# Two cross-attention layers with a feature-wise FFN and mixture of experts

A Trainium2 kernel in raw Bass, and a series of changes to it. Each change is traced through the code, then its result is given.

The kernel keeps 32 sequences in SBUF as G = 8 groups of four, in `x_all` and `ctxT_all`, and runs one instruction stream per engine. In the first layer `ab_step` overlaps attention on group `i + 1` with the feed-forward part of group `i`; a second attention layer and eight gated experts follow. SP loads the context one group at a time into `ctx_raw`, and PE turns it, ACT copies it to `ctxA` and Pool keeps it in `ctxT_all`. Pool also loads each expert's weights into the staging buffers `w1_raw` and `w2_raw` and splits them into high and low parts. Semaphores written by hand order the engines, and `start` adds LEAD = 2 at the outset to each one listed in `SIGNALS`.

## The inputs

The reference program's inputs, by name, type and shape:

~~~text
x: float32 [32, 128, 128]
ctx_1024: float32 [32, 128, 128]
L0_xattn_Wq: float32 [128, 128]
L0_xattn_bq: float32 [128]
L0_xattn_Wk: float32 [128, 128]
L0_xattn_bk: float32 [128]
L0_xattn_Wv: float32 [128, 128]
L0_xattn_bv: float32 [128]
L0_xattn_Wo: float32 [128, 128]
L0_xattn_bo: float32 [128]
L0_ffn_Win: float32 [128, 64]
L0_ffn_bin_: float32 [64]
L0_ffn_W1: float32 [64, 16]
L0_ffn_b1: float32 [64, 16]
L0_ffn_W2: float32 [64, 16]
L0_ffn_b2: float32 [64]
L0_ffn_Wout: float32 [64, 128]
L0_ffn_bout: float32 [128]
L1_xattn_ln_gamma: float32 [128]
L1_xattn_ln_beta: float32 [128]
L1_xattn_w_q: float32 [128, 1024]
L1_xattn_w_kv: float32 [128, 2048]
L1_xattn_w_out: float32 [1024, 128]
L1_xattn_b_out: float32 [128]
L1_xattn_gate: float32 [1]
L1_ffn_Wg: float32 [128, 8]
L1_ffn_bg: float32 [8]
L1_ffn_W1: float32 [8, 128, 512]
L1_ffn_b1: float32 [8, 512]
L1_ffn_W2: float32 [8, 512, 128]
L1_ffn_b2: float32 [8, 128]
~~~

## The kernel

This version passes the check below. Parts that the changes do not touch are left out, as marked.

~~~python
from contextlib import ExitStack
import concourse.bass as bass
from concourse import mybir
F32 = mybir.dt.float32
F32R = mybir.dt.float32r
F16 = mybir.dt.float16
I32 = mybir.dt.int32
U32 = mybir.dt.uint32
ALU = mybir.AluOpType
ACT = mybir.ActivationFunctionType
AX_X = mybir.AxisListType.X
P = 128
B = 32
J = 4
G = B // J
N = J * P
TOPK = 32
BLANK = -3.0e38
M, INNER = 64, 16
HT = M * INNER // P
HEADS, DH = 16, 64
QUADS = HEADS // 4 * J
E, HID = 8, 512
HC = HID // P
LN_EPS = 1e-5
GATE_EPS = 1e-12
LEAD = 2
A_PH, B_PH, C_PH = range(3)
W2SCALE = 256
C_NORM, D_NORM = 2 * G, 3 * G
class Own:
    def __init__(self, eng, sem, gone_by):
        self.eng, self.sem, self.gone_by = eng, sem, gone_by
        self.base, self.n, self.i, self.per, self.first = 0, 0, 0, 0, 0
    def loop(self, i, first, per):
        self.base += self.n
        self.i, self.first, self.per, self.n = i, first, per, 0
    def end_loop(self, rounds):
        assert self.n == self.per, f"{self.n} marks in a round, {self.per} said"
        self.base += rounds * self.per
        self.i, self.per, self.first, self.n = 0, 0, 0, 0
    def did(self, ins):
        ins.then_inc(self.sem, 1)
        self.n += 1
    def after(self):
        self.eng.wait_ge(self.sem, self.i * self.per + (self.base - self.first * self.per + self.n))
    def after_apart(self):
        self.after()
        self.eng.sem_inc(self.gone_by, 1)
def build(nc, t, out):
    with ExitStack() as ctx:
        def sb(name, shape, dt=F32):
            return ctx.enter_context(nc.sbuf_tensor(name, shape, dt))
        def sem(name):
            return ctx.enter_context(nc.semaphore(name))
        x_all = sb("x_all", [P, G, N])
        ctxT_all = sb("ctxT_all", [P, G, N])
        ctx_raw = sb("ctx_raw", [P, N])
# ... lines 59 to 138 left out
        gm = sb("gm", [P, 2, J, E])
        gnext = sb("gnext", [P, J, E])
        gw = sb("gw", [P, J, E])
        gT = ctx_raw[0:E, :]
        acc = c32
        zb = vp[:, :, :].rearrange("p j n -> p (j n)").rearrange("p (k n) -> p k n", n=N)
        w1_raw = c32
        w2_raw = sb("w2_raw", [P, HC, P])
        vflat = vp[:, :, :].rearrange("p j n -> p (j n)")
        wq_raw = vflat[:, 0:1024]
        wkv_raw = vflat[:, 1024:3072]
        wo_raw = vflat[:, 3072:4096].rearrange("p (a n) -> p a n", n=P)
        qflat = qp[:, :, :].rearrange("p h n -> p (h n)")
        wT = [qflat[:, 1024 * k:1024 * (k + 1)].rearrange("p (a n) -> p a n", n=P) for k in range(3)]
        w1b = qflat[:, 3072:4096]
        wz32 = w2hi[:, :, :].rearrange("p a n -> p (a n)").bitcast(F32)[:, 0:1024]
        woutrep = w2lo[:, :, :].rearrange("p a n -> p (a n)").bitcast(F32)[:, 0:1024].rearrange("p (k n) -> p k n", n=P)
        ps = ctx.enter_context(nc.psum_tensor("ps", [P, 8, N], F32))
        ld_w0 = sem("ld_w0")
        ld_rows = sem("ld_rows")
        ld_small = sem("ld_small")
        ld_w = sem("ld_w")
        ld_wo = sem("ld_wo")
        ld_e = sem("ld_e")
        e_split = sem("e_split")
        ctx_kept = sem("ctx_kept")
        xb_ok = sem("xb_ok")
        ld_x = [sem(f"ld_x{k}") for k in range(3)]
        ld_ctx = sem("ld_ctx")
        ident_ok = sem("ident_ok")
        pool_own = sem("pool_own")
        pool_own2 = sem("pool_own2")
        dve_own = sem("dve_own")
        act_own = sem("act_own")
        gone_by = sem("gone_by")
        set_pe = sem("set_pe")
        set_act = sem("set_act")
        set_dve = sem("set_dve")
        xn_ok = sem("xn_ok")
        xn_turned = sem("xn_turned")
        x32_ok = sem("x32_ok")
        xsplit_ok = sem("xsplit_ok")
        ctx_turned = sem("ctx_turned")
        ctxA_ok = sem("ctxA_ok")
        x_done = [sem(f"x_done{p}") for p in range(3)]
        a_q, a_k, a_v, a_s, a_t, a_o = map(sem, ("a_q", "a_k", "a_v", "a_s", "a_t", "a_o"))
        a_qe, a_ke, a_ve, a_se, a_te = map(sem, ("a_qe", "a_ke", "a_ve", "a_se", "a_te"))
        a_first = sem("a_first")
        a_exp = sem("a_exp")
        a_p = sem("a_p")
        b_z, b_r, b_o = map(sem, ("b_z", "b_r", "b_o"))
        c_fed, c_qe, c_ve, c_s, c_max = map(sem, ("c_fed", "c_qe", "c_ve", "c_s", "c_max"))
        c_exp, c_norm, c_t, c_te, c_pv = map(sem, ("c_exp", "c_norm", "c_t", "c_te", "c_pv"))
        c_csplit, c_c32 = sem("c_csplit"), sem("c_c32")
        d_lg, d_lgs, d_ex, d_gate, d_gt, d_gte, d_b2, d_init = map(
            sem, ("d_lg", "d_lgs", "d_ex", "d_gate", "d_gt", "d_gte", "d_b2", "d_init"))
        d_hi = sem("d_hi")
        d_h = sem("d_h")
        d_l1, d_g, d_l2, d_comb, d_store = map(sem, ("d_l1", "d_g", "d_l2", "d_comb", "d_store"))
        SIGNALS = {
            "pe": (xn_turned, ctx_turned, a_q, a_k, a_v, a_s, a_t, a_o, b_z, b_o, c_fed, c_s, c_t, c_pv,
                   d_lg, d_gt, d_b2, d_l1, d_l2),
            "act": (x32_ok, ctxA_ok, a_qe, a_ke, a_ve, a_se, a_te, a_exp, b_r, c_qe, c_exp, c_te, d_ex, d_g, d_gte,
                    d_hi),
            "dve": (xn_ok, xsplit_ok, a_first, a_p, c_ve, c_max, c_norm, c_csplit, d_lgs, d_gate,
                    d_init, d_comb, d_h, *x_done),
            "pool": (pool_own2, c_c32, e_split, ctx_kept, xb_ok),
        }
        def start(eng, who):
            for s in SIGNALS[who]:
                eng.sem_inc(s, LEAD)
        NW0, NROWS, NSMALL, NLW, NWO = 4, 14, 10, 3, P // INNER
        def grp(a, i):
            return a[:, bass.ds(i, 1), :].rearrange("p a n -> p (a n)")
        def blk(a, j):
            return a[:, P * j:P * (j + 1)]
        def bank(b):
            return ps[:, b, :]
        def groups(eng, step):
            with eng.Fori(0, G - 1) as i:
                step(i, False)
            step(G - 1, True)
        FEEDS = []
        for s in range(QUADS):
            if s // 4 % 2 == 0:
                FEEDS += [("q", s, 0), ("q", s, 1)]
            FEEDS += [("v", s, 0)]
        NF = len(FEEDS)
        def q_before(f):
            return sum(kind == "q" for kind, _, _ in FEEDS[:f])
        SETUP_BANKS = (0, 1, 2)
        def four_heads(w, s):
            return w[:, :].rearrange("p (g a o n) -> p g a o n", g=2, a=4, o=2)[:, s % 4 // 2, :, s % 2, :]
        Z_BANKS = (0, 1, 4)
        TURN = 7
        block = ctx.enter_context(nc.Block())
        @block.sync
        def _(sp):
            sp.sem_inc(d_store, 16 * LEAD)
            x_v = t["x"].rearrange("(g j) t d -> t g j d", j=J)
            c_v = t["ctx_1024"].rearrange("(g j) t d -> t g j d", j=J)
            def load_ctx(i):
                if not isinstance(i, int):
                    sp.wait_ge(ctx_turned, LEAD + i)
                    sp.sem_inc(gone_by, 1)
                sp.dma_start(ctx_raw[:, :].rearrange("p (j d) -> p j d", j=J),
                             c_v[:, bass.ds(i, 1), :, :].rearrange("t a j d -> t (a j) d")).then_inc(ld_ctx, 16)
            sp.dma_start(x_all[:, 0, :].rearrange("p (j d) -> p j d", j=J), x_v[:, 0, :, :]).then_inc(ld_x[0], 16)
            for k, name in enumerate(("L0_xattn_Wq", "L0_xattn_Wk", "L0_xattn_Wv", "L0_xattn_Wo")):
                sp.dma_start(w0raw[:, k, :], t[name]).then_inc(ld_w0, 16)
            load_ctx(0)
            def row(a):
                return a.rearrange("(a n) -> a n", a=1)
            for r, name in enumerate(("L0_xattn_bq", "L0_xattn_bk", "L1_xattn_ln_gamma", "L1_xattn_ln_beta",
                                      "L0_xattn_bv")):
                sp.dma_start(vrows[r:r + 1, :], row(t[name])).then_inc(ld_rows, 16)
            sp.dma_start(vrows[5:6, 0:M], row(t["L0_ffn_b2"])).then_inc(ld_rows, 16)
            sp.dma_start(vrows[5:6, M:P], row(t["L0_ffn_b2"])).then_inc(ld_rows, 16)
            for r in (6, 7):
                sp.dma_start(vrows[r:r + 1, :], row(t["L0_xattn_bq"])).then_inc(ld_rows, 16)
            flat = "(k q) h -> k (q h)"
            sp.dma_start(w1row[:, :], t["L0_ffn_W1"].rearrange(flat, k=HT)).then_inc(ld_rows, 16)
            sp.dma_start(b1row[:, :], t["L0_ffn_b1"].rearrange(flat, k=HT)).then_inc(ld_rows, 16)
            sp.dma_start(w2row[:, :], t["L0_ffn_W2"].rearrange(flat, k=HT)).then_inc(ld_rows, 16)
            sp.dma_start(binrow[:, 0:M // HT], t["L0_ffn_bin_"].rearrange("(k q) -> k q", k=HT)).then_inc(ld_rows, 16)
            sp.dma_start(moe_b1row[:, :], t["L1_ffn_b1"].rearrange("e (c p) -> (e c) p", p=P)).then_inc(ld_rows, 16)
            sp.dma_start(wq_raw, t["L1_xattn_w_q"]).then_inc(ld_w, 16)
            sp.dma_start(wkv_raw, t["L1_xattn_w_kv"]).then_inc(ld_w, 16)
            sp.dma_start(wo_raw, t["L1_xattn_w_out"].rearrange("(a p) n -> p a n", p=P)).then_inc(ld_w, 16)
            sp.dma_start(x_all[:, 1, :].rearrange("p (j d) -> p j d", j=J), x_v[:, 1, :, :]).then_inc(ld_x[1], 16)
            wo4 = t["L0_ffn_Wout"].rearrange("(k q) n -> q k n", k=HT)
            for q in range(P // INNER):
                sp.dma_start(woutrep[INNER * q:INNER * (q + 1), :, :],
                             wo4[q:q + 1, :, :].to_broadcast([INNER, HT, P])).then_inc(ld_wo, 16)
            sp.dma_start(x_all[:, 2:G, :].rearrange("p g (j d) -> p g j d", j=J), x_v[:, 2:G, :, :]).then_inc(ld_x[2], 16)
            with sp.Fori(1, G) as i:
                sp.wait_ge(ld_ctx, 16 * i)
                sp.sem_inc(gone_by, 1)
                load_ctx(i)
            out_v = out.rearrange("(g j) t d -> t g j d", j=J)
            with sp.Fori(0, G) as i:
                sp.wait_ge(d_comb, LEAD + E * i + E)
                sp.sem_inc(gone_by, 1)
                sp.dma_start(out_v[:, bass.ds(i, 1), :, :].rearrange("t a j d -> t (a j) d"),
                             acc[:, :].rearrange("p (j d) -> p j d", j=J)).then_inc(d_store, 16)
            sp.wait_ge(d_store, 16 * LEAD + 16 * G)
        @block.gpsimd
        def _(pool):
            start(pool, "pool")
            pool.memset(ident[:, :], 0.0).then_inc(pool_own, 1)
            pool.iota(iota_i[:, :], pattern=[[1, E]], base=0, channel_multiplier=0).then_inc(pool_own, 1)
            pool.wait_ge(pool_own, 2)
            pool.affine_select(out=ident[:, :], in_=ident[:, :], compare_op=ALU.not_equal, fill=1.0, base=0,
                               pattern=[[-1, P]], channel_multiplier=1).then_inc(ident_ok, 1)
            pool.tensor_copy(iota[:, :], iota_i[:, :]).then_inc(ident_ok, 1)
            def row(a):
                return a.rearrange("(a n) -> a n", a=1)
            for r, name in enumerate(("L0_xattn_bo", "L0_ffn_bout", "L1_xattn_b_out")):
                pool.dma_start(bo_in[:, r, :], row(t[name]).to_broadcast([P, P])).then_inc(ld_small, 16)
            pool.dma_start(gate[:, :], row(t["L1_xattn_gate"]).to_broadcast([P, 1])).then_inc(ld_small, 16)
            pool.dma_start(win[:, :], t["L0_ffn_Win"]).then_inc(ld_small, 16)
            pool.dma_start(w1b, row(t["L0_ffn_W1"].rearrange("m h -> (m h)")).to_broadcast([P, M * INNER])).then_inc(ld_small, 16)
            pool.dma_start(wout0[:, :], t["L0_ffn_Wout"]).then_inc(ld_small, 16)
            pool.dma_start(bg[:, :], row(t["L1_ffn_bg"]).to_broadcast([P, E])).then_inc(ld_small, 16)
            pool.dma_start(wg[:, :], t["L1_ffn_Wg"]).then_inc(ld_small, 16)
            pool.dma_start(b2e[:, :], t["L1_ffn_b2"]).then_inc(ld_small, 16)
            def add_bias(i, count, bias):
                pool.wait_ge(xn_ok, LEAD + count)
                x = grp(x_all, i).rearrange("p (j d) -> p j d", j=J)
                pool.tensor_tensor(x, x, bias[:, :].unsqueeze(1).to_broadcast([P, J, P]), ALU.add).then_inc(xb_ok, 1)
            def keep_ctx(i):
                pool.wait_ge(ctxA_ok, LEAD + i + 1)
                pool.tensor_copy(grp(ctxT_all, i), ctxA).then_inc(ctx_kept, 1)
            def load_expert(e):
                pool.wait_ge(e_split, LEAD + e)
                pool.wait_ge(pool_own2, LEAD + e)
                pool.sem_inc(gone_by, 1)
                pool.dma_start(w1_raw[:, :].unsqueeze(1),
                               t["L1_ffn_W1"].rearrange("e p h -> p e h")[:, bass.ds(e, 1), :]).then_inc(ld_e, 16)
                pool.dma_start(w2_raw[:, :, :],
                               t["L1_ffn_W2"].rearrange("e (c p) n -> p e c n", p=P)[:, bass.ds(e, 1), :, :]
                               .rearrange("p a c n -> p (a c) n")).then_inc(ld_e, 16)
            def split_expert(e):
                pool.wait_ge(ld_e, 32 * e + 32)
                w = w1hi[:, :].rearrange("p (e h) -> p e h", e=E)[:, bass.ds(e, 1), :]
                l = w1lo[:, :].rearrange("p (e h) -> p e h", e=E)[:, bass.ds(e, 1), :]
                w2 = w2hi[:, :, :].rearrange("p (e c) n -> p e (c n)", e=E)[:, bass.ds(e, 1), :]
                l2 = w2lo[:, :, :].rearrange("p (e c) n -> p e (c n)", e=E)[:, bass.ds(e, 1), :]
                raw, raw2 = w1_raw[:, :].unsqueeze(1), w2_raw[:, :, :].rearrange("p c n -> p (c n)").unsqueeze(1)
                pool.tensor_copy(w, raw).then_inc(pool_own, 1)
                pool.tensor_scalar(raw2, raw2, float(W2SCALE), None, ALU.mult).then_inc(pool_own, 1)
                pool.wait_ge(pool_own, 3 * e + 4)
                pool.tensor_copy(w2, raw2).then_inc(pool_own, 1)
                pool.tensor_tensor(l, raw, w.bitcast(F32), ALU.subtract).then_inc(pool_own2, 1)
                pool.wait_ge(pool_own, 3 * e + 5)
                pool.tensor_tensor(l2, raw2, w2, ALU.subtract).then_inc(e_split, 1)
            def a_step(g):
                keep_ctx(g + 1)
                add_bias(g + 1, 2 * g + 2, boA)
                if isinstance(g, int):
                    pool.wait_ge(set_dve, 13)
                add_bias(g, 2 * g + 3, boB)
            load_expert(0)
            keep_ctx(0)
            pool.wait_ge(set_dve, 3)
            add_bias(0, 1, boA)
            a_step(0)
            with pool.Fori(0, G - 2) as i:
                a_step(i + 1)
                split_expert(i)
                load_expert(i + 1)
            add_bias(G - 1, 2 * G, boB)
            split_expert(E - 2)
            load_expert(E - 1)
            split_expert(E - 1)
            pool.wait_ge(ctx_kept, LEAD + G)
            pool.wait_ge(pool_own2, LEAD + E)
            for j in range(J):
                pool.tensor_copy(blk(c32, j), ctxT_all[:, 0, P * j:P * (j + 1)]).then_inc(c_c32, 1)
            with pool.Fori(0, G - 1) as i:
                add_bias(i, C_NORM + 1 + i, boC)
                for j in range(J):
                    pool.wait_ge(c_s, LEAD + QUADS * i + 4 * j + 4)
                    pool.tensor_copy(blk(c32, j), blk(grp(ctxT_all, i + 1), j)).then_inc(c_c32, 1)
            add_bias(G - 1, C_NORM + G, boC)
        @block.tensor
        def _(pe):
            start(pe, "pe")
            def turn(dst, src, n=P, mark=None):
                ins = pe.transpose(dst, src, ident[0:n, 0:n])
                if mark is not None:
                    ins.then_inc(mark, 1)
            def split_mm(dst, wh, wl, ah, al, mark=None):
                pe.matmul(dst, wh, ah, start=True, stop=False)
                pe.matmul(dst, wh, al, start=False, stop=False)
                ins = pe.matmul(dst, wl, ah, start=False, stop=True)
                if mark is not None:
                    ins.then_inc(mark, 1)
            def turn_x(n, *free):
                pe.wait_ge(xn_ok, LEAD + n + 1)
                pe.wait_ge(x32_ok, LEAD + n)
                for s, v in free:
                    pe.wait_ge(s, LEAD + v)
                for j in range(J):
                    turn(blk(bank(TURN), j), blk(xn, j), mark=xn_turned if j == J - 1 else None)
            def turn_ctx(i, x_count):
                pe.wait_ge(ld_ctx, 16 * i + 16)
                pe.wait_ge(x32_ok, LEAD + x_count)
                for j in range(J):
                    turn(blk(bank(TURN), j), blk(ctx_raw, j), mark=ctx_turned if j == J - 1 else None)
            def a_key(g):
                pe.wait_ge(a_qe, LEAD + g)
                pe.wait_ge(ctxA_ok, LEAD + g + 1)
                pe.matmul(bank(3), w0T[:, 1, :], ctxA, start=True, stop=True).then_inc(a_k, 1)
            def a_value(g):
                pe.wait_ge(a_ve, LEAD + g)
                pe.wait_ge(ctxA_ok, LEAD + g + 1)
                for j in range(J):
                    ins = pe.matmul(blk(bank(4), j), blk(ctxA, j), wvo[:, :], start=True, stop=True)
                ins.then_inc(a_v, 1)
            def a_query(g, x_count):
                pe.wait_ge(x32_ok, LEAD + x_count)
                pe.wait_ge(a_ke, LEAD + g + 1)
                pe.matmul(bank(3), w0T[:, 0, :], x32[:, :], start=True, stop=True).then_inc(a_q, 1)
            def a_scores(g):
                pe.wait_ge(a_qe, LEAD + g + 1)
                pe.wait_ge(a_se, LEAD + g)
                for j in range(J):
                    ins = pe.matmul(blk(bank(5), j), blk(qA, j), blk(kA, j), start=True, stop=True)
                ins.then_inc(a_s, 1)
            def a_turn(g):
                pe.wait_ge(a_p, LEAD + J * g + J)
                pe.wait_ge(x_done[A_PH], LEAD + J * g)
                for j in range(J):
                    turn(blk(bank(6), j), blk(eA, j), mark=a_t if j == J - 1 else None)
            def a_attend(g):
                pe.wait_ge(a_te, LEAD + g + 1)
                pe.wait_ge(a_ve, LEAD + g + 1)
                for j in range(J):
                    ins = pe.matmul(blk(bank(6), j), blk(ptA, j), blk(vA, j), start=True, stop=True)
                ins.then_inc(a_o, 1)
            def b_hidden(i, v_count):
                pe.wait_ge(xsplit_ok, LEAD + i + 1)
                for k in range(HT):
                    pe.wait_ge(b_r, LEAD + HT * i + max(k - 2, 0))
                    if k == 2:
                        pe.wait_ge(a_ve, LEAD + v_count)
                    w = slice(P * k, P * (k + 1))
                    split_mm(bank(Z_BANKS[k % 3]), wzhi[:, w], wzlo[:, w], xhi[:, :], xlo[:, :], mark=b_z)
# ... lines 428 to 437 left out
            def ab_step(i, more=True):
                g = i + 1
                b_hidden(i, g + 1)
                if more:
                    turn_ctx(g + 1, 2 * g + 1)
                b_out(i, (0,))
                if more:
                    a_key(g + 1)
                a_turn(g)
                b_out(i, (1,))
                a_attend(g)
                if more:
                    a_value(g + 1)
                b_out(i, (2,))
                if more:
                    turn_x(2 * g + 1, (ctxA_ok, g + 2))
                b_out(i, (3,))
                if more:
                    a_query(g + 1, 2 * g + 2)
                    a_scores(g + 1)
                    turn_x(2 * g + 2)
                else:
                    turn_x(2 * g + 1)
# ... lines 461 to 472 left out
            turn(cb[:, B1C:B1C + 32], moe_b1row[:, :], 32)
            pe.wait_ge(set_dve, 1)
            turn(cb[:, CC:CC + 8], crow[:, :], 8, mark=set_pe)
            a_key(0)
            pe.wait_ge(set_act, 2)
            a_value(0)
            a_query(0, 1)
            pe.wait_ge(set_dve, 2)
            pe.wait_ge(ld_small, 16 * NSMALL)
            pe.matmul(blk(bank(2), 1), bcol[:, 0, :], w0T[:, 2, :], start=True, stop=True)
# ... lines 483 to 485 left out
            for k in range(3):
                for half in range(2):
                    s = 2 * k + half
                    b = SETUP_BANKS[s % 3]
                    if s == 2:
                        pe.wait_ge(set_dve, 3)
                    if s >= 3:
                        pe.wait_ge(set_act, s + 1)
# ... lines 494 to 496 left out
            def per_head(s):
                b = SETUP_BANKS[s % 3]
                pe.wait_ge(set_act, min(9, 7 + s))
                if s >= 3:
                    pe.wait_ge(set_dve, 6 + s - 3)
                for a in range(4):
                    h = 8 * (s % 4 // 2) + 2 * a + s % 2
                    r = DH * (h % 2)
                    left, right = (wT[0], wT[1]) if s < 4 else (wT[2], wo_raw)
                    ins = pe.matmul(blk(bank(b), a), left[r:r + DH, h // 2, :], right[r:r + DH, h // 2, :],
                                    start=True, stop=True)
                ins.then_inc(set_pe, 1)
            turn_ctx(1, 1)
            a_key(1)
            a_turn(0)
            a_attend(0)
            a_value(1)
            for s in range(3):
                per_head(s)
            turn_x(1, (ctxA_ok, 2))
            a_query(1, 2)
            a_scores(1)
            for s in range(3, 5):
                per_head(s)
            turn_x(2)
            for s in range(5, 8):
                per_head(s)
            pe.wait_ge(set_dve, 13)
            with pe.Fori(0, G - 2) as i:
                ab_step(i)
            ab_step(G - 2, False)
            b_hidden(G - 1, G)
            b_out(G - 1, (0, 1, 2, 3))
            turn_x(C_NORM)
            def c_step(i, first=False, last=False, tail=False):
                def feed_bank(f):
                    if f < 2:
                        pe.wait_ge(c_ve, LEAD + QUADS * i)
                        pe.wait_ge(c_qe, LEAD + 16 * i)
                    else:
                        kind, s, a = FEEDS[f - 2]
                        if kind == "q":
                            pe.wait_ge(c_qe, LEAD + 16 * i + q_before(f - 2) + 1)
                        else:
                            pe.wait_ge(c_ve, LEAD + QUADS * i + s + 1)
                    return bank(4 + f % 2)
                def feed_q(f):
                    b = feed_bank(f)
                    _, s, a = FEEDS[f]
                    c = slice(0, N // 2) if s < 8 else slice(N // 2, N)
                    for k in range(2):
                        h = 4 * (s % 4) + 2 * a + k
                        w = slice(P * h, P * (h + 1))
                        split_mm(b[:, N // 2 * k:N // 2 * (k + 1)], mhi[:, w], mlo[:, w], xhi[:, c], xlo[:, c],
                                 mark=c_fed if k else None)
                def feed_v(f):
                    b = feed_bank(f)
                    _, s, _ = FEEDS[f]
                    j, q = s // 4, s % 4
                    if q == 0:
                        pe.wait_ge(c_csplit, LEAD + J * i + j + 1)
                    w = slice(N * q, N * (q + 1))
                    split_mm(b, blk(chi, j), blk(clo, j), vohi[:, w], volo[:, w], mark=c_fed)
                def scores(s):
                    j, q = s // 4, s % 4
                    if q == 0:
                        pe.wait_ge(c_c32, LEAD + J * i + j + 1)
                    if j % 2 == 0:
                        pe.wait_ge(c_qe, LEAD + 16 * i + 8 * (j // 2) + 2 * q + 2)
# ... lines 566 to 570 left out
                def turn_p(u):
                    pe.wait_ge(c_norm, LEAD + QUADS * i + u + 1)
                    pe.wait_ge(c_te, LEAD + QUADS * i + (max(u - 1, 0) if first else u - 1))
                    for a in range(4):
                        turn(blk(bank(2 + u % 2), a), blk(pr[:, u % 4, :], a), mark=c_t if a == 3 else None)
# ... lines 576 to 606 left out
            def logits(n):
                pe.wait_ge(x32_ok, LEAD + D_NORM + n + 1)
                for j in range(J):
                    ins = pe.matmul(bank(6)[:, E * j:E * (j + 1)], blk(x32, j), wg[:, :], start=True, stop=True)
                ins.then_inc(d_lg, 1)
# ... lines 612 to 664 left out
        def _(act):
# ... lines 666 to 675 left out
            def empty_ctx(g):
                act.wait_ge(ctx_turned, LEAD + g + 1)
                act.wait_ge(a_v, LEAD + g)
                act.wait_ge(a_k, LEAD + g)
                act.wait_ge(ctx_kept, LEAD + g)
                act.activation(ctxA, bank(TURN), ACT.Copy).then_inc(ctxA_ok, 1)
            def a_key(g):
                act.wait_ge(a_k, LEAD + g + 1)
                act.wait_ge(a_s, LEAD + g)
                act.activation(kA, bank(3), ACT.Identity, bias=cols[:, VC + 1:VC + 2]).then_inc(a_ke, 1)
            def a_value(g):
                act.wait_ge(a_v, LEAD + g + 1)
                act.wait_ge(a_o, LEAD + g)
                act.activation(vA, bank(4), ACT.Copy).then_inc(a_ve, 1)
            def a_query(g):
                act.wait_ge(a_q, LEAD + g + 1)
                act.wait_ge(a_s, LEAD + g)
                act.activation(qA, bank(3), ACT.Identity, bias=cols[:, VC:VC + 1]).then_inc(a_qe, 1)
            def a_scores(g):
                act.wait_ge(a_s, LEAD + g + 1)
                act.wait_ge(a_exp, LEAD + g)
                act.activation(sA, bank(5), ACT.Copy, scale=P ** -0.5).then_inc(a_se, 1)
            def a_exps(g):
                act.wait_ge(a_first, LEAD + g + 1)
                act.wait_ge(a_se, LEAD + g + 1)
                act.wait_ge(a_t, LEAD + g)
                for j in range(J):
                    ins = act.activation(blk(eA, j), blk(sA, j), ACT.Exp, bias=negA[:, j:j + 1])
                ins.then_inc(a_exp, 1)
            def a_turned(g):
                act.wait_ge(a_t, LEAD + g + 1)
                act.wait_ge(a_o, LEAD + g)
                act.activation(ptA, bank(6), ACT.Copy).then_inc(a_te, 1)
            def b_hidden(i, ks):
                act.wait_ge(b_o, LEAD + i)
                for k in ks:
                    act.wait_ge(b_z, LEAD + HT * i + k + 1)
                    act.activation(zb[:, k, :], bank(Z_BANKS[k % 3]), ACT.Relu, bias=cols[:, CC + k:CC + k + 1]).then_inc(b_r, 1)
            def ab_step(i, more=True):
                g = i + 1
                b_hidden(i, range(0, 4))
                a_exps(g)
                b_hidden(i, range(4, HT))
                if more:
                    empty_ctx(g + 1)
                    a_key(g + 1)
                a_turned(g)
                if more:
                    a_value(g + 1)
                    empty_turn(2 * g + 1, False, (xsplit_ok, g))
                    a_query(g + 1)
                    a_scores(g + 1)
                    empty_turn(2 * g + 2, False, (a_q, g + 2), (b_z, HT * i + HT))
                else:
                    empty_turn(2 * g + 1, False, (xsplit_ok, g), (b_z, HT * i + HT))
# ... lines 731 to 749 left out
            def per_head(s):
                act.wait_ge(set_pe, 11 + s)
                src = bank(SETUP_BANKS[s % 3]).rearrange("p (a n) -> p a n", n=P)
                if s < 4:
                    act.activation(four_heads(mhi, s), src, ACT.Copy, scale=-1.0 / 8).then_inc(act_own, 1)
                else:
                    act.activation(four_heads(vohi, s), src, ACT.Copy, scale=tgate[:, 0:1]).then_inc(act_own, 1)
# ... lines 757 to 807 left out
            def gate_exp(n):
                act.wait_ge(d_lgs, LEAD + n + 1)
                act.activation(ge[:, :, :], lg[:, :, :], ACT.Exp).then_inc(d_ex, 1)
# ... lines 811 to 833 left out
        def _(dve):
            start(dve, "dve")
            own = Own(dve, dve_own, gone_by)
            def moments(src):
                dve.sem_inc(gone_by, 1)
                for j in range(J):
                    own.did(dve.bn_stats(stats[:, j, :], blk(src, j)))
# ... lines 841 to 870 left out
            MOMENTS, RSTD, SCALE = 2 * J + 1, 11, J - 1
            NORM = MOMENTS + RSTD + SCALE
            def norm(src, n):
                moments(src)
                rstd()
                scale(src, n)
            def split_x(n):
                dve.wait_ge(x32_ok, LEAD + n + 1)
                own.did(dve.tensor_copy(xhi[:, :], x32[:, :]))
                own.after()
                dve.tensor_tensor(xlo[:, :], x32[:, :], xhi[:, :].bitcast(F32), ALU.subtract).then_inc(xsplit_ok, 1)
            def choose(g):
                dve.wait_ge(a_se, LEAD + g + 1)
                dve.sem_inc(gone_by, 1)
                for r in range(TOPK // 8):
                    src = sA if r == 0 else work
# ... lines 887 to 904 left out
                                             accum_out=sumA[:, j:j + 1]).then_inc(a_p, 1)
                dve.wait_ge(a_p, LEAD + J * g + J)
                own.did(dve.reciprocal(rA[:, :], sumA[:, :]))
            CHOOSE = 8 * J + 1
            def a_update(g, xb_count):
                dve.wait_ge(a_o, LEAD + g + 1)
                dve.wait_ge(xb_ok, LEAD + xb_count)
                own.after()
                for j in range(J):
                    xj = blk(grp(x_all, g), j)
                    dve.scalar_tensor_tensor(xj, blk(bank(6), j), rA[:, j:j + 1], xj, ALU.mult,
                                             ALU.add).then_inc(x_done[A_PH], 1)
            def b_update(i, xb_count):
                dve.wait_ge(b_o, LEAD + i + 1)
                dve.wait_ge(xb_ok, LEAD + xb_count)
                x = grp(x_all, i)
                dve.tensor_tensor(x, x, bank(2), ALU.add).then_inc(x_done[B_PH], 1)
            def ab_step(i, more=True):
                g = i + 1
                choose(g)
                if more:
                    norm(grp(x_all, i + 2), 2 * g + 1)
                a_update(g, 2 * i + 2)
                dve.wait_ge(x_done[A_PH], LEAD + J * g + J)
                norm(grp(x_all, g), 2 * g + 2 if more else 2 * g + 1)
                b_update(i, 2 * i + 3)
                split_x(2 * g + 2 if more else 2 * g + 1)
            dve.wait_ge(ld_x[0], 16)
            norm(x_all[:, 0, :], 0)
            dve.wait_ge(ld_rows, 16 * NROWS)
            own.did(dve.tensor_tensor(crow[:, :].rearrange("k (q h) -> k q h", h=INNER),
                                      w1row[:, :].rearrange("k (q h) -> k q h", h=INNER),
                                      binrow[:, 0:M // HT].unsqueeze(2).to_broadcast([HT, M // HT, INNER]), ALU.mult))
            own.after()
            dve.tensor_tensor(crow[:, :], crow[:, :], b1row[:, :], ALU.add).then_inc(set_dve, 1)
            dve.wait_ge(set_act, 3)
            own.did(dve.tensor_copy(bcol[:, 0, :], cols[:, VC + 4:VC + 5].to_broadcast([P, P])))
            dve.tensor_copy(bcol[0:M, 1, :], cols[0:M, VC + 5:VC + 6].to_broadcast([M, P])).then_inc(set_dve, 1)
            dve.wait_ge(ld_small, 16 * NSMALL)
            dve.wait_ge(set_pe, 4)
            own.did(dve.tensor_tensor(boA[:, :], blk(bank(2), 1), bo_in[:, 0, :], ALU.add))
            own.after()
            dve.tensor_tensor(boB[:, :], blk(bank(2), 2), bo_in[:, 1, :], ALU.add).then_inc(set_dve, 1)
            choose(0)
            own.did(dve.tensor_tensor(wz32.rearrange("p (m h) -> p m h", h=INNER),
                                      w1b.rearrange("p (m h) -> p m h", h=INNER),
                                      win[:, :].unsqueeze(2).to_broadcast([P, M, INNER]), ALU.mult))
            own.after()
            own.did(dve.tensor_copy(wzhi[:, :], wz32))
            own.after()
            dve.tensor_tensor(wzlo[:, :], wz32, wzhi[:, :].bitcast(F32), ALU.subtract).then_inc(set_dve, 1)
            a_update(0, 1)
            def per_head(s):
                dve.wait_ge(act_own, 2 + s)
                src = bank(SETUP_BANKS[s % 3]).rearrange("p (a n) -> p a n", n=P)
                if s < 4:
                    dve.scalar_tensor_tensor(four_heads(mlo, s), src, -1.0 / 8, four_heads(mhi, s).bitcast(F32),
                                             ALU.mult, ALU.subtract).then_inc(set_dve, 1)
                else:
                    dve.scalar_tensor_tensor(four_heads(volo, s), src, tgate[:, 0:1], four_heads(vohi, s).bitcast(F32),
                                             ALU.mult, ALU.subtract).then_inc(set_dve, 1)
            dve.wait_ge(ld_wo, 16 * NWO)
            for k in range(HT):
                ins = dve.tensor_scalar(w2o[:, k, :], woutrep[:, k, :], cols[:, W2C + k:W2C + k + 1], None, ALU.mult)
            ins.then_inc(set_dve, 1)
            dve.wait_ge(ld_x[1], 16)
            norm(x_all[:, 1, :], 1)
            for s in range(3):
                per_head(s)
            dve.wait_ge(x_done[A_PH], LEAD + J)
            norm(x_all[:, 0, :], 2)
            dve.wait_ge(act_own, 1)
            own.did(dve.tensor_scalar(boC[:, :], bo_in[:, 2, :], tgate[:, 0:1], None, ALU.mult))
            for s in range(3, 5):
                per_head(s)
            split_x(2)
            for s in range(5, 8):
                per_head(s)
            dve.wait_ge(ld_x[2], 16)
            with dve.Fori(0, G - 2) as i:
                own.loop(i, 0, CHOOSE + 2 * NORM + 1)
                ab_step(i)
            own.end_loop(G - 2)
            ab_step(G - 2, False)
            def split_ctx(src, j):
                own.did(dve.tensor_copy(blk(chi, j), src))
                own.after()
                dve.tensor_tensor(blk(clo, j), src, blk(chi, j).bitcast(F32), ALU.subtract).then_inc(c_csplit, 1)
            dve.wait_ge(ctx_kept, LEAD + 1)
            for j in range(J):
                split_ctx(ctxT_all[:, 0, P * j:P * (j + 1)], j)
            dve.wait_ge(x_done[B_PH], LEAD + 1)
            moments(x_all[:, 0, :])
            rstd()
            scale(x_all[:, 0, :])
            own.after()
            norm(xn1, C_NORM)
            b_update(G - 1, 2 * G)
            split_x(C_NORM)
            def c_step(i, first=False, last=False, tail=False):
                nxt = None if tail else x_all[:, 0, :] if last else grp(x_all, i + 1)
                for s in range(QUADS, QUADS + 5) if tail else range(QUADS):
                    if s % 4 == 0 and (s >= 8 or not first):
                        j = s // 4 - 2
                        dve.wait_ge(c_pv, LEAD + QUADS * i + 4 * j + 4)
                        if j == 0:
                            dve.wait_ge(xb_ok, LEAD + C_NORM + 1 + i)
                        xj = blk(grp(x_all, i if j >= 0 else i - 1), j % J)
                        dve.tensor_tensor(xj, xj, bank(6)[:, 0:P], ALU.add).then_inc(x_done[C_PH], 1)
                    if s < QUADS:
# ... lines 1015 to 1021 left out
                    if u < QUADS and (u >= 0 or not first):
# ... lines 1023 to 1025 left out
                        pv = pr[:, u % 4, :].rearrange("p (a n) -> p a n", n=P)
                        dve.tensor_tensor(pv, pv, prec[:, u % 4, :].unsqueeze(2).to_broadcast([P, 4, P]),
                                          ALU.mult).then_inc(c_norm, 1)
                    if s == 2 and not last:
# ... lines 1030 to 1069 left out
            def acc_init(i):
                dve.wait_ge(d_b2, LEAD + i + 1)
                dve.wait_ge(d_store, 16 * LEAD + 16 * i)
                dve.tensor_tensor(acc[:, :], grp(x_all, i), bank(6), ALU.add).then_inc(d_init, 1)
                dve.wait_ge(d_init, LEAD + i + 1)
            def bcast(a):
                return a.unsqueeze(2).to_broadcast([P, J, E])
            def gate_logits(n):
                dve.wait_ge(d_lg, LEAD + n + 1)
                own.did(dve.tensor_tensor(lg[:, :, :], bank(6)[:, 0:J * E].rearrange("p (j e) -> p j e", e=E),
                                          bg[:, :].unsqueeze(1).to_broadcast([P, J, E]), ALU.add))
                own.after()
                own.did(dve.tensor_reduce(lmax[:, :], lg[:, :, :], AX_X, ALU.max))
                own.after()
                dve.tensor_tensor(lg[:, :, :], lg[:, :, :], bcast(lmax[:, :]), ALU.subtract).then_inc(d_lgs, 1)
            def gates(n):
# ... lines 1086 to 1100 left out
                for k in range(2):
                    own.did(dve.tensor_tensor(gm[:, k, :, :], iota[:, :].unsqueeze(1).to_broadcast([P, J, E]),
                                              bcast(gif[:, :, k]), ALU.is_equal))
                own.after()
# ... lines 1105 to 1115 left out
            def use_gates(*free):
                own.after()
                for s, v in free:
                    dve.wait_ge(s, LEAD + v)
                dve.tensor_scalar(gw[:, :, :], gnext[:, :, :], 1.0 / W2SCALE, None, ALU.mult).then_inc(d_gate, 1)
            def d_step(i, last):
                dve.wait_ge(d_gate, LEAD + i + 1)
                for s in range(1, E + 3):
# ... lines 1124 to 1138 left out
                    if not last:
                        if s == 1:
                            moments(grp(x_all, i + 1))
                        elif s == 2:
                            rstd()
                            scale(grp(x_all, i + 1), D_NORM + 1 + i)
                        elif s == 6:
                            gate_logits(i + 1)
# ... lines 1147 to 1154 left out
            GATES = 2 + 3 + 2 * J + 1 + 2 + 1 + 1 + 1 + 1 + 1 + 1
# ... lines 1156 to 1160 left out
_INS = ['x', 'ctx_1024', 'L0_xattn_Wq', 'L0_xattn_bq', 'L0_xattn_Wk', 'L0_xattn_bk', 'L0_xattn_Wv', 'L0_xattn_bv',
        'L0_xattn_Wo', 'L0_xattn_bo', 'L0_ffn_Win', 'L0_ffn_bin_', 'L0_ffn_W1', 'L0_ffn_b1', 'L0_ffn_W2',
        'L0_ffn_b2', 'L0_ffn_Wout', 'L0_ffn_bout', 'L1_xattn_ln_gamma', 'L1_xattn_ln_beta', 'L1_xattn_w_q',
        'L1_xattn_w_kv', 'L1_xattn_w_out', 'L1_xattn_b_out', 'L1_xattn_gate', 'L1_ffn_Wg', 'L1_ffn_bg',
        'L1_ffn_W1', 'L1_ffn_b1', 'L1_ffn_W2', 'L1_ffn_b2']
def kernel(**inputs):
    import numpy as np
# ... lines 1168 to 1171 left out
    for name in _INS:
        a = np.ascontiguousarray(inputs[name])
        arrays[f"in_{name}"] = a
        t[name] = nc.dram_tensor(f"in_{name}", a.shape, mybir.dt.from_np(a.dtype), kind="ExternalInput").ap()
    out = nc.dram_tensor("out_0", (B, P, P), F32, kind="ExternalOutput").ap()
# ... lines 1177 to 1180 left out
~~~

## The check

Each version is built for the chip and then run in the instruction-level simulator with its race detector on. The run must end, and the outputs must be finite and agree with the reference within bounds. A version can fail by a data race (a PSUM bank conflict among them), a semaphore race, a deadlock, NaN or inf, wrong values, a read of memory that it has not written, or a refusal by the build. The simulator fills memory that was never written with NaN and refuses most reads of bytes that still belong to an earlier tile.

## Change 1, to the kernel above

~~~diff
--- before.py
+++ after.py
@@ -27,6 +27,7 @@
 LEAD = 2
 A_PH, B_PH, C_PH = range(3)
 W2SCALE = 256
+PSCALE, VSCALE = 1024, 64
 C_NORM, D_NORM = 2 * G, 3 * G
 class Own:
     def __init__(self, eng, sem, gone_by):
@@ -202,7 +203,7 @@
                     d_hi),
             "dve": (xn_ok, xsplit_ok, a_first, a_p, c_ve, c_max, c_norm, c_csplit, d_lgs, d_gate,
                     d_init, d_comb, d_h, *x_done),
-            "pool": (pool_own2, c_c32, e_split, ctx_kept, xb_ok),
+            "pool": (c_c32, e_split, ctx_kept, xb_ok),
         }
         def start(eng, who):
             for s in SIGNALS[who]:
@@ -243,6 +244,16 @@
                     sp.sem_inc(gone_by, 1)
                 sp.dma_start(ctx_raw[:, :].rearrange("p (j d) -> p j d", j=J),
                              c_v[:, bass.ds(i, 1), :, :].rearrange("t a j d -> t (a j) d")).then_inc(ld_ctx, 16)
+            def load_expert(e):
+                sp.wait_ge(e_split, LEAD + e)
+                sp.sem_inc(gone_by, 1)
+                sp.dma_start(w1_raw[:, :].unsqueeze(1),
+                             t["L1_ffn_W1"].rearrange("e p h -> p e h")[:, bass.ds(e, 1), :]).then_inc(ld_e, 16)
+                sp.dma_start(w2_raw[:, :, :],
+                             t["L1_ffn_W2"].rearrange("e (c p) n -> p e c n", p=P)[:, bass.ds(e, 1), :, :]
+                             .rearrange("p a c n -> p (a c) n")).then_inc(ld_e, 16)
+                sp.wait_ge(ld_e, 32 * e + 32)
+                sp.sem_inc(gone_by, 1)
             sp.dma_start(x_all[:, 0, :].rearrange("p (j d) -> p j d", j=J), x_v[:, 0, :, :]).then_inc(ld_x[0], 16)
             for k, name in enumerate(("L0_xattn_Wq", "L0_xattn_Wk", "L0_xattn_Wv", "L0_xattn_Wo")):
                 sp.dma_start(w0raw[:, k, :], t[name]).then_inc(ld_w0, 16)
@@ -275,6 +286,8 @@
                 sp.wait_ge(ld_ctx, 16 * i)
                 sp.sem_inc(gone_by, 1)
                 load_ctx(i)
+                load_expert(i - 1)
+            load_expert(G - 1)
             out_v = out.rearrange("(g j) t d -> t g j d", j=J)
             with sp.Fori(0, G) as i:
                 sp.wait_ge(d_comb, LEAD + E * i + E)
@@ -309,15 +322,6 @@
             def keep_ctx(i):
                 pool.wait_ge(ctxA_ok, LEAD + i + 1)
                 pool.tensor_copy(grp(ctxT_all, i), ctxA).then_inc(ctx_kept, 1)
-            def load_expert(e):
-                pool.wait_ge(e_split, LEAD + e)
-                pool.wait_ge(pool_own2, LEAD + e)
-                pool.sem_inc(gone_by, 1)
-                pool.dma_start(w1_raw[:, :].unsqueeze(1),
-                               t["L1_ffn_W1"].rearrange("e p h -> p e h")[:, bass.ds(e, 1), :]).then_inc(ld_e, 16)
-                pool.dma_start(w2_raw[:, :, :],
-                               t["L1_ffn_W2"].rearrange("e (c p) n -> p e c n", p=P)[:, bass.ds(e, 1), :, :]
-                               .rearrange("p a c n -> p (a c) n")).then_inc(ld_e, 16)
             def split_expert(e):
                 pool.wait_ge(ld_e, 32 * e + 32)
                 w = w1hi[:, :].rearrange("p (e h) -> p e h", e=E)[:, bass.ds(e, 1), :]
@@ -338,7 +342,6 @@
                 if isinstance(g, int):
                     pool.wait_ge(set_dve, 13)
                 add_bias(g, 2 * g + 3, boB)
-            load_expert(0)
             keep_ctx(0)
             pool.wait_ge(set_dve, 3)
             add_bias(0, 1, boA)
@@ -346,13 +349,11 @@
             with pool.Fori(0, G - 2) as i:
                 a_step(i + 1)
                 split_expert(i)
-                load_expert(i + 1)
             add_bias(G - 1, 2 * G, boB)
-            split_expert(E - 2)
-            load_expert(E - 1)
-            split_expert(E - 1)
+            split_expert(G - 2)
+            split_expert(G - 1)
             pool.wait_ge(ctx_kept, LEAD + G)
-            pool.wait_ge(pool_own2, LEAD + E)
+            pool.wait_ge(pool_own2, E)
             for j in range(J):
                 pool.tensor_copy(blk(c32, j), ctxT_all[:, 0, P * j:P * (j + 1)]).then_inc(c_c32, 1)
             with pool.Fori(0, G - 1) as i:
~~~

The change moves the expert weight loads from the gpsimd queue to the sync queue, interleaves them with the context loads, and drops the `pool_own2` wait and its `LEAD` offset. Two things are to be checked: whether `e_split` alone shows that every Pool read of `w1_raw` and `w2_raw` has finished before the next `load_expert`, and whether the waits of `load_ctx`, `load_expert` and `split_expert` can always be met in order.

`split_expert(e)` ends with `pool.tensor_tensor(l2, raw2, w2, ALU.subtract).then_inc(e_split, 1)`. Both reads of `w1_raw` stand earlier on the same queue, though the one into `l` marks only `pool_own2`. The Trainium skill's page "GPSIMD Engine Reference" says that each core starts an instruction after finishing its share of the one before, and that completion needs all eight cores. So `e_split` at LEAD + e + 1 covers every read of both staging buffers. `pool_own2` now starts at 0, and E = 8 splits bring it to the 8 that Pool waits for.

SP's trip n runs `load_ctx(n)`, which needs context n - 1 turned, then `load_expert(n - 1)`, which needs `split_expert(n - 2)`. Pool reaches that split after `a_step(n - 1)`, whose `keep_ctx(n)` and `add_bias` waits need contexts only up to n, already requested in this trip. The split's own weights came in trip n - 1.

After the loop, `load_expert(7)` needs `e_split` at 9, which `split_expert(6)` gives. Every wait depends only on earlier steps.

Verdict: it passes the check.

Result: the version passed the check.

## Change 2, on top of change 1

~~~diff
--- before.py
+++ after.py
@@ -27,7 +27,6 @@
 LEAD = 2
 A_PH, B_PH, C_PH = range(3)
 W2SCALE = 256
-PSCALE, VSCALE = 1024, 64
 C_NORM, D_NORM = 2 * G, 3 * G
 class Own:
     def __init__(self, eng, sem, gone_by):
@@ -322,6 +321,15 @@
             def keep_ctx(i):
                 pool.wait_ge(ctxA_ok, LEAD + i + 1)
                 pool.tensor_copy(grp(ctxT_all, i), ctxA).then_inc(ctx_kept, 1)
+            def load_expert(e):
+                pool.wait_ge(e_split, LEAD + e)
+                pool.wait_ge(pool_own2, LEAD + e)
+                pool.sem_inc(gone_by, 1)
+                pool.dma_start(w1_raw[:, :].unsqueeze(1),
+                               t["L1_ffn_W1"].rearrange("e p h -> p e h")[:, bass.ds(e, 1), :]).then_inc(ld_e, 16)
+                pool.dma_start(w2_raw[:, :, :],
+                               t["L1_ffn_W2"].rearrange("e (c p) n -> p e c n", p=P)[:, bass.ds(e, 1), :, :]
+                               .rearrange("p a c n -> p (a c) n")).then_inc(ld_e, 16)
             def split_expert(e):
                 pool.wait_ge(ld_e, 32 * e + 32)
                 w = w1hi[:, :].rearrange("p (e h) -> p e h", e=E)[:, bass.ds(e, 1), :]
@@ -342,6 +350,7 @@
                 if isinstance(g, int):
                     pool.wait_ge(set_dve, 13)
                 add_bias(g, 2 * g + 3, boB)
+            load_expert(0)
             keep_ctx(0)
             pool.wait_ge(set_dve, 3)
             add_bias(0, 1, boA)
~~~

The change adds a `load_expert` to the gpsimd block and calls it once for expert 0, keeps the sync queue's loads, and removes two unused constants. Two things are to be checked: whether `pool_own2` can reach `LEAD + e` at that call, and whether `ld_e` and the writes to `w1_raw` and `w2_raw` stay matched to one expert at a time with both queues loading.

In the version it starts from, `SIGNALS` lists `(c_c32, e_split, ctx_kept, xb_ok)` for Pool, so `pool_own2` begins at 0 without LEAD. Its increments come one per `split_expert`, on the Pool queue. The new `load_expert(0)` stands ahead of every split and executes `pool.wait_ge(pool_own2, LEAD + e)`, which asks for 2. Pool can only supply that 2 by passing this wait, so it waits for itself.

`keep_ctx(0)` lies behind the wait, so `ctx_kept` stays at 2 and ACT's `empty_ctx(1)` needs 3. `ctxA_ok` stays at 3 and PE's `a_key(1)` needs 4. `a_attend(0)` follows that call, so `a_o` stays at 2 and DVE's `a_update(0, 1)` needs 3. SP gets through its own `load_expert(0)`, then needs `e_split` at 3 for `load_expert(1)` and finds 2.

The second place holds another fault: both queues would load expert 0 unordered, adding 64 to `ld_e` where one expert is worth 32. Pool's wait comes before its two DMAs, so they are never issued and the deadlock is met first.

Verdict: it deadlocks.

Result: the version deadlocked.

~~~text
DeadlockException: Deadlock detected!
simulate(): machine quiescent with 10 timeline(s) still parked — deadlock:
  Core 0: PL waits for an instruction of its own.
  The program has branches, so an instruction said to be still to come may never run.
  Core 0: PL is stuck at I-174 (EventSemaphore, just before kernel.py:328): pool_own2 (Sem115) is 0 and must be >= 2. PL I-249 (TensorTensor, kernel.py:344) would add 1, but comes 29 instructions after this wait, on the same engine; 2 more instructions would add to it.
  Core 0: DVE is stuck at I-5417 (EventSemaphore, just before kernel.py:925): a_o (Sem136) is 2 and must be >= 3. PE I-465 (Matmult, kernel.py:428) would add 1, but comes 10 instructions after I-453, where PE is stuck; 2 more instructions would add to it.
[cut]
~~~

## Change 3, on top of change 1

~~~diff
--- before.py
+++ after.py
@@ -27,7 +27,6 @@
 LEAD = 2
 A_PH, B_PH, C_PH = range(3)
 W2SCALE = 256
-PSCALE, VSCALE = 1024, 64
 C_NORM, D_NORM = 2 * G, 3 * G
 class Own:
     def __init__(self, eng, sem, gone_by):
@@ -164,7 +163,7 @@
         e_split = sem("e_split")
         ctx_kept = sem("ctx_kept")
         xb_ok = sem("xb_ok")
-        ld_x = [sem(f"ld_x{k}") for k in range(3)]
+        ld_x = sem("ld_x")
         ld_ctx = sem("ld_ctx")
         ident_ok = sem("ident_ok")
         pool_own = sem("pool_own")
@@ -254,7 +253,7 @@
                              .rearrange("p a c n -> p (a c) n")).then_inc(ld_e, 16)
                 sp.wait_ge(ld_e, 32 * e + 32)
                 sp.sem_inc(gone_by, 1)
-            sp.dma_start(x_all[:, 0, :].rearrange("p (j d) -> p j d", j=J), x_v[:, 0, :, :]).then_inc(ld_x[0], 16)
+            sp.dma_start(x_all[:, 0, :].rearrange("p (j d) -> p j d", j=J), x_v[:, 0, :, :]).then_inc(ld_x, 16)
             for k, name in enumerate(("L0_xattn_Wq", "L0_xattn_Wk", "L0_xattn_Wv", "L0_xattn_Wo")):
                 sp.dma_start(w0raw[:, k, :], t[name]).then_inc(ld_w0, 16)
             load_ctx(0)
@@ -276,12 +275,12 @@
             sp.dma_start(wq_raw, t["L1_xattn_w_q"]).then_inc(ld_w, 16)
             sp.dma_start(wkv_raw, t["L1_xattn_w_kv"]).then_inc(ld_w, 16)
             sp.dma_start(wo_raw, t["L1_xattn_w_out"].rearrange("(a p) n -> p a n", p=P)).then_inc(ld_w, 16)
-            sp.dma_start(x_all[:, 1, :].rearrange("p (j d) -> p j d", j=J), x_v[:, 1, :, :]).then_inc(ld_x[1], 16)
+            sp.dma_start(x_all[:, 1, :].rearrange("p (j d) -> p j d", j=J), x_v[:, 1, :, :]).then_inc(ld_x, 16)
             wo4 = t["L0_ffn_Wout"].rearrange("(k q) n -> q k n", k=HT)
             for q in range(P // INNER):
                 sp.dma_start(woutrep[INNER * q:INNER * (q + 1), :, :],
                              wo4[q:q + 1, :, :].to_broadcast([INNER, HT, P])).then_inc(ld_wo, 16)
-            sp.dma_start(x_all[:, 2:G, :].rearrange("p g (j d) -> p g j d", j=J), x_v[:, 2:G, :, :]).then_inc(ld_x[2], 16)
+            sp.dma_start(x_all[:, 2:G, :].rearrange("p g (j d) -> p g j d", j=J), x_v[:, 2:G, :, :]).then_inc(ld_x, 16)
             with sp.Fori(1, G) as i:
                 sp.wait_ge(ld_ctx, 16 * i)
                 sp.sem_inc(gone_by, 1)
@@ -522,7 +521,6 @@
             turn_x(2)
             for s in range(5, 8):
                 per_head(s)
-            pe.wait_ge(set_dve, 13)
             with pe.Fori(0, G - 2) as i:
                 ab_step(i)
             ab_step(G - 2, False)
@@ -930,7 +928,7 @@
                 norm(grp(x_all, g), 2 * g + 2 if more else 2 * g + 1)
                 b_update(i, 2 * i + 3)
                 split_x(2 * g + 2 if more else 2 * g + 1)
-            dve.wait_ge(ld_x[0], 16)
+            dve.wait_ge(ld_x, 16)
             norm(x_all[:, 0, :], 0)
             dve.wait_ge(ld_rows, 16 * NROWS)
             own.did(dve.tensor_tensor(crow[:, :].rearrange("k (q h) -> k q h", h=INNER),
@@ -968,7 +966,7 @@
             for k in range(HT):
                 ins = dve.tensor_scalar(w2o[:, k, :], woutrep[:, k, :], cols[:, W2C + k:W2C + k + 1], None, ALU.mult)
             ins.then_inc(set_dve, 1)
-            dve.wait_ge(ld_x[1], 16)
+            dve.wait_ge(ld_x, 32)
             norm(x_all[:, 1, :], 1)
             for s in range(3):
                 per_head(s)
@@ -981,7 +979,7 @@
             split_x(2)
             for s in range(5, 8):
                 per_head(s)
-            dve.wait_ge(ld_x[2], 16)
+            dve.wait_ge(ld_x, 48)
             with dve.Fori(0, G - 2) as i:
                 own.loop(i, 0, CHOOSE + 2 * NORM + 1)
                 ab_step(i)
~~~

The change replaces the three `ld_x` semaphores by one with cumulative waits, removes the tensor block's last setup wait, `pe.wait_ge(set_dve, 13)`, and deletes two unused constants. Two things are to be checked: whether `ld_x` at 16 and 32 proves that the particular `x_all` load has landed, and whether `b_hidden` writes its `Z_BANKS` only after DVE's `per_head` reads of those banks.

SP issues the three `x_all` loads, each with `.then_inc(ld_x, 16)`, and only other DMA starts stand between them. All three can be in flight together. Each spans 128 partitions and so runs on 16 engines, each adding 1 when its share lands. The Trainium skill's page "DMA: Bandwidth & Descriptors" warns that early completions of a later DMA on a shared semaphore can fill an earlier one's count. `dve.wait_ge(ld_x, 16)` can pass on 15 increments from group 0 and one from group 1, and `norm(x_all[:, 0, :], 0)` then reads bytes that have not landed. Nothing orders the second load's rise from 16 to 32 after that wait: a semaphore race. The wait for 32 is open to the third load likewise.

The second place is also broken. DVE's `per_head(6)` reads bank 0 and marks `set_dve` 12. PE's `per_head(7)` waits on `set_dve` only for 10, and `b_hidden(0)` for the `xsplit_ok` of `split_x(2)`, which precedes that read. PE may write bank 0 during it. The `ld_x` wait precedes every DVE `per_head`, so its race is met first.

Verdict: it fails with a semaphore race.

Result: the version failed with a semaphore race.

~~~text
SemaphoreRace: SP (I-76) increments semaphore 109:ld_x from 16 to 32 and is not ordered after DVE (I-5290)'s wait for it >= 16, which can be met by SP (I-53) (incremented it to 16) and also by this update: on hardware the wait may pass after either.
~~~
